# A change to a kernel

A Trainium2 kernel in raw Bass for eight cores. Each change is traced through the code before it is run; then its result is given, and at the end why.

## The inputs

From the reference program:

~~~python
kernel_name = 'mk_sandwich_d1_jaxref_1024_717a54'
~~~

The reference program's inputs, by name, type and shape, before any split over the cores:

~~~text
L0_attn_x: float32 [8, 4096, 1024]
L0_attn_norm1_w: float32 [1024]
L0_attn_norm1_b: float32 [1024]
L0_attn_gate_w: float32 [1024, 2048]
L0_attn_gate_b: float32 [2048]
L0_attn_state_w: float32 [1024, 1024]
L0_attn_state_b: float32 [1024]
L0_attn_out_w: float32 [1024, 1024]
L0_attn_out_b: float32 [1024]
L0_attn_norm2_w: float32 [1024]
L0_attn_norm2_b: float32 [1024]
L0_attn_mlp_w1: float32 [1024, 4096]
L0_attn_mlp_b1: float32 [4096]
L0_attn_mlp_w2: float32 [4096, 1024]
L0_attn_mlp_b2: float32 [1024]
L0_ffn_router_w: float32 [1024, 8]
L0_ffn_router_b: float32 [8]
L0_ffn_sw1: float32 [1024, 2048]
L0_ffn_sb1: float32 [2048]
L0_ffn_sw2: float32 [2048, 1024]
L0_ffn_sb2: float32 [1024]
L0_ffn_rw1: float32 [8, 1024, 2048]
L0_ffn_rb1: float32 [8, 2048]
L0_ffn_rw2: float32 [8, 2048, 1024]
L0_ffn_rb2: float32 [8, 1024]
~~~

## The kernel

This version passes the check below. Parts that the changes do not touch are left out, as marked.

~~~python
import numpy as np
from contextlib import ExitStack
import concourse.bass as bass
import concourse.mybir as mybir
from concourse.bass_utils import run_bass_kernel_spmd
F32 = mybir.dt.float32
BF16 = mybir.dt.bfloat16
I32 = mybir.dt.int32
AF = mybir.ActivationFunctionType
ALU = mybir.AluOpType
AX = mybir.AxisListType
D = 1024
DC = 8
TT = 512
TC = 4
HM = 4096
HF = 2048
# ... lines 18 to 41 stand in the diff
    dx = nc.dram_tensor("x", [S, D], F32, kind="ExternalInput")
    dy = nc.dram_tensor("y", [S, D], F32, kind="ExternalOutput")
# ... lines 44 to 57 left out
    d_id = nc.dram_tensor("ident_f32", [128, 128], F32, kind="ExternalInput")
    d_bconst = nc.dram_tensor("bconst", [128, 512], BF16, kind="ExternalInput")
    d_slot0 = nc.dram_tensor("slot0", [NSL, 2], I32, kind="ExternalInput")
# ... lines 61 to 67 stand in the diff
    ec1 = [nc.dram_tensor(f"ec1{h}", [NE * 128, 8192], BF16, kind="Internal") for h in "ab"]
    ec2 = [nc.dram_tensor(f"ec2{h}", [NE * 128, 8192], BF16, kind="Internal") for h in "ab"]
    sc1 = nc.dram_tensor("sc1", [128, 8 * HF], BF16, kind="Internal")
    sc2 = nc.dram_tensor("sc2", [128, 16 * D], BF16, kind="Internal")
    yd = nc.dram_tensor("yd", [NT, 128, 4096], BF16, kind="Internal")
    x1d = nc.dram_tensor("x1d", [S, D], F32, kind="Internal")
# ... lines 74 to 78 left out
    sb = lambda n, s, d=F32: ctx.enter_context(nc.sbuf_tensor(n, s, d))
    ident = sb("ident", [128, 128])
    bconst = sb("bconst_s", [128, 512], BF16)
    identb, tri, ones128 = bconst[:, 0:128], bconst[:, 128:256], bconst[:, 256:384]
    ones_b = bconst[0:1, 256:384]
    iotas = sb("iotas_s", [128, 64])
    IO_E, IO_E4, IO_P, IO_J = 0, 8, 16, 20
    rowsb = sb("rowsb", [1, 2048 + 16], BF16)
    rb2all = sb("rb2all", [NE + 1, 1024], BF16)
    w2kT = sb("w2kT", [NE + 1, S], BF16)
    routw = sb("routw", [128, 64], BF16)
    colsb = sb("colsb", [128, 128])
    CB_STATE, CB_GATE, CB_MLP1, CB_SB1 = 0, 8, 24, 56
# ... lines 92 to 95 left out
    hcol = sb("hcol", [128, 16])
    stx = sb("stx", [128, 48])
# ... lines 98 to 103 stand in the diff
    r01 = sb("r01", [128, 8])
    rr = sb("rr", [128, 4])
# ... lines 106 to 113 left out
    tmp = sb("tmp", [128, 32])
    w2k = sb("w2k", [128, 32])
    mb = sb("mb", [128, 32], BF16)
    runb = sb("runb", [128, 8])
# ... lines 118 to 134 left out
    at = lambda n, off, s, d=F32: nc.alloc_sbuf_tensor_at(n, s, d, offset=A0 + off * K)
    GW = at("GW", 0, [128, 16384], BF16)
    STW = at("STW", 32, [128, 8192], BF16)
    X0 = [at("X0a", 48, [128, 4096]), at("X0b", 64, [128, 4096])]
    Ftn = at("Ftn", 80, [128, 4096])
# ... lines 140 to 144 left out
    DR = [at(f"DR{i}", 144 + 2 * i, [128, 512]) for i in range(2)]
    Bys = [at(f"Bys{i}", 152 + 8 * i, [128, 4096], BF16) for i in range(2)]
# ... lines 147 to 160 stand in the diff
           [at("EW1ba", 48, [128, 8192], BF16), at("EW1bb", 64, [128, 8192], BF16)]]
    EW2 = [[at("EW2aa", 32, [128, 8192], BF16), at("EW2ab", 112, [128, 8192], BF16)],
# ... lines 163 to 165 left out
    RB = [at(f"RB{i}", 148 + i, [128, 16]) for i in range(2)]
    HE = [at(f"HE{i}", 152 + 8 * i, [128, 16 * GT], BF16) for i in range(2)]
# ... lines 168 to 170 left out
    HS = [at("HS0", 32, [128, 8192], BF16), at("HS1", 112, [128, 8192], BF16)]
    AC = [at(f"AC{i}", 80 + 4 * i, [128, D]) for i in range(4)]
# ... lines 173 to 186 stand in the diff
        c_pt0 c_pt1 c_pt2 c_xg0 c_xg1 c_w10a c_w10b c_w11a c_w11b c_w20a c_w20b c_w21a c_w21b
        c_f1a c_f1b c_f2a c_f2b
# ... lines 189 to 191 left out
    sm = {n: ctx.enter_context(nc.semaphore(n)) for n in names}
# ... lines 193 to 197 left out
    rows_t = lambda d, t: d.ap()[t * TT:(t + 1) * TT, :].rearrange("(tc p) f -> p tc f", p=128)
    fold = lambda buf: buf[:, :].rearrange("p (tc f) -> p tc f", f=D)
    chunk = lambda d, c: d.ap()[c * 128:(c + 1) * 128, :]
    on = lambda ap: bass.IndirectOffsetOnAxis(ap=ap, axis=0)
# ... lines 202 to 213 stand in the diff
    convs = [(ec[h].ap()[e * 128:(e + 1) * 128, :].rearrange("p (c n) -> p c n", n=1024),
              kcn(dw["rw1"].ap()[e], 0, h * 1024, 1024) if ec is ec1 else kcn(dw["rw2"].ap()[e], h * 1024, 0, 1024))
             for e in range(NE) for ec in (ec1, ec2) for h in range(2)]
# ... lines 217 to 221 left out
    def sync_program(q):
        q.dma_start(ident[:, :], d_id.ap()).then_inc(sm["c_id"], 16)
        q.dma_start(fold(X0[0]), rows_t(dx, 0)).then_inc(c_x[0], 16)
# ... lines 225 to 231 left out
        q.dma_start(Bys[0][:, 0:2 * D].bitcast(F32), dw["state_b"].ap()).then_inc(sm["c_sb"], 16)
        q.dma_start(sld.ap(), d_slot0.ap()).then_inc(sm["c_sl0"], 16)
        for t in range(NT):
            if t + 2 < NT:
                q.wait_ge(sm["v_tn"], t + 1)
                q.dma_start(fold(X0[t % 2]), rows_t(dx, t + 2)).then_inc(c_x[t % 2], 16)
            else:
                q.wait_ge(sm["v_tn"], t + 1)
                q.dma_start(fold(M[t % 2]), rows_t(dx, t % 2)).then_inc(sm[f"c_m{t % 2}"], 16)
            if t >= 1:
                q.wait_ge(sm["v_scan"], 8 * t)
# ... lines 243 to 303 stand in the diff
                q.wait_ge(sm["p_sh"], 16 * (t - 1))
            q.dma_start(XL[t % 2][:, :], xtd.ap()[t]).then_inc(sm[f"c_xl{t % 2}"], 16)
# ... lines 306 to 343 left out
    def gpsimd_program(g):
        def cast(i):
            dst, source = convs[i]
            g.dma_start(dst, source).then_inc(sm[f"c_cv{i // 4}"], 16)
# ... lines 348 to 365 left out
        for t in range(NT - 1):
            g.wait_ge(sm["p_state"], 16 * t + 1)
            if t < 2:
                for i in range(9 * t, 9 * t + 9):
                    src, k0, n0 = man[i]
                    g.dma_start(wcache.ap()[i].rearrange("p (c n) -> p c n", n=512),
                                kcn(dw[src].ap(), k0, n0, 512)).then_inc(sm["c_rc"], 16)
# ... lines 373 to 377 left out
        def scatter_ids(t):
            g.wait_ge(sm["v_idx"], t + 1)
            for n in range(TC * t, TC * t + TC):
                for i in range(2):
# ... lines 382 to 395 stand in the diff
        bound = g.to_reg(NE * 128 - 1)
        g.wait_ge(sm["c_sca"], 16 * 8 * NT)
# ... lines 398 to 417 left out
        def load_first(j, h):
# ... lines 419 to 425 stand in the diff
        def load_second(j, h):
            if j < 2:
                g.wait_ge(sm["v_tn4"], NT)
                g.wait_ge(sm["c_x1"], 16 * NT)
# ... lines 430 to 475 left out
    def tensor_program(pe):
        def piece(kind, t, i):
            g = RIDX[(kind, t, i)]
            pe.wait_ge(sm[f"c_r{g % NR}"], 16 * (g // NR + 1))
            return RS[g % NR]
# ... lines 481 to 515 left out
        def state(t, fo):
# ... lines 517 to 521 left out
            for which in range(2):
# ... lines 523 to 528 left out
                for kc in range(DC):
                    c0 = kc * 1024 + fo * 128
                    ins = pe.matmul(BK(4 + (2 * fo + which) % 4), STW[:, c0:c0 + 128],
# ... lines 532 to 605 stand in the diff
            pe.wait_ge(sm["v_fin"], 4 * (t + 1))
            for tc in range(TC):
                for kc in range(DC):
                    pe.matmul(BK(3)[:, tc * 8:tc * 8 + 8], xT[:, kc * 512 + tc * 128: kc * 512 + (tc + 1) * 128],
                              routw[:, kc * 8:(kc + 1) * 8], start=(kc == 0), stop=False)
                ins = pe.matmul(BK(3)[:, tc * 8:tc * 8 + 8], ones_b, rowsb[0:1, 2048:2048 + 8],
# ... lines 612 to 632 stand in the diff
        for fc in range(DC):
            tr1(0, fc)
        for t in range(NT):
# ... lines 636 to 642 left out
            for fo in range(8):
# ... lines 644 to 646 left out
                    tr1(t + 1, 5 + 2 * fo)
# ... lines 648 to 675 stand in the diff
        weights_t(NT - 1)
        tensor_experts(pe)
        tensor_shared(pe)
    def tensor_experts(pe):
        def transposed(j):
# ... lines 681 to 684 left out
            for q in range(2):
                if j >= 1:
                    pe.wait_ge(sm["a_he"], 16 * (j - 1) + 13 + q)
                for kk in range(4):
                    for h in range(2):
                        ins = pe.transpose(BKB(q)[:, kk * GT + h * 128:kk * GT + (h + 1) * 128],
# ... lines 691 to 734 left out
    def tensor_shared(pe):
# ... lines 736 to 749 left out
        for t in range(NT):
# ... lines 751 to 753 left out
            for tc in range(TC):
                for fh in range(2):
                    n = 8 * t + 2 * tc + fh
                    bk = 4 + n % 4
# ... lines 758 to 762 left out
                    pe.matmul(BK(bk), w2kT[:, t * TT + tc * 128:t * TT + (tc + 1) * 128],
                              rb2all[:, fh * 512:(fh + 1) * 512], start=False, stop=True).then_inc(sm["p_sw2"], 1)
    def scalar_program(s):
        def xnf(t, fc):
            s.wait_ge(sm["p_tr1"], 8 * t + fc + 1)
            s.activation(XNF[:, fc * 512:(fc + 1) * 512], BK(fc % 4), AF.Identity,
                         scale=colsb[:, CB_N1W + fc:CB_N1W + fc + 1],
                         bias=colsb[:, CB_N1B + fc:CB_N1B + fc + 1]).then_inc(sm["a_xnf"], 1)
# ... lines 771 to 785 stand in the diff
            xnf(0, fc)
        for t in range(NT):
            for fo in range(8):
                s.wait_ge(sm["p_gate"], 16 * t + fo + 1)
                s.activation(BK(fo % 4), BK(fo % 4), AF.Silu,
                             bias=colsb[:, CB_GATE + fo:CB_GATE + fo + 1]).then_inc(sm["a_silu"], 1)
            for fo in range(8):
                s.wait_ge(sm["p_gate"], 16 * t + 8 + fo + 1)
                s.activation(Bgg[:, fo * 512:(fo + 1) * 512], BK(fo % 4), AF.Silu,
                             bias=colsb[:, CB_GATE + 8 + fo:CB_GATE + 8 + fo + 1]).then_inc(sm["a_gg"], 1)
# ... lines 796 to 798 left out
            else:
                s.wait_ge(sm["v_scan"], 8 * t)
            s.activation(dtmp[:, :], BK(7), AF.Exp, bias=bbar[:, 0:1])
            s.drain()
            s.activation(drep[:, :], dtmp[:, :], AF.Ln, bias=1.0).then_inc(sm["a_ds"], 1)
            s.drain()
            s.activation(darep[:, :], drep[:, :], AF.Exp, scale=-1.0).then_inc(sm["a_da"], 1)
            if t + 1 < NT:
                s.wait_ge(sm["v_xg"], 8 * (t + 1))
# ... lines 808 to 828 stand in the diff
            if j >= 2:
                s.wait_ge(sm["p_e2"], 4 * (j - 1))
            for hc in range(16):
                s.wait_ge(sm["p_e1"], 16 * j + hc + 1)
                s.activation(HE[par][:, hc * GT:(hc + 1) * GT], BK(hc % 4)[:, 0:GT], AF.Gelu,
                             bias=RB[par][:, hc:hc + 1]).then_inc(sm["a_he"], 1)
        for t in range(NT):
            for hc in range(16):
                s.wait_ge(sm["p_sh"], 16 * t + hc + 1)
# ... lines 838 to 843 left out
    def vector_program(v):
        def newton(dst, var, n):
            v.tensor_scalar(nv[:, 0:n], var, EPS, None, ALU.add)
            v.drain()
            v.tensor_scalar(ni[:, 0:n], nv[:, 0:n].bitcast(I32), 1, None, ALU.logical_shift_right)
            v.drain()
            v.tensor_scalar(dst.bitcast(I32), ni[:, 0:n], -1.0, 1597463007.0, ALU.mult, ALU.add)
            v.drain()
            for _ in range(3):
                v.scalar_tensor_tensor(nt_[:, 0:n], dst, -0.5, dst, ALU.mult, ALU.mult)
                v.drain()
                v.tensor_tensor(nt_[:, 0:n], nt_[:, 0:n], nv[:, 0:n], ALU.mult)
                v.drain()
                v.scalar_tensor_tensor(dst, nt_[:, 0:n], 1.5, dst, ALU.add, ALU.mult)
                v.drain()
        def stats(src, st, mv):
            for tc in range(TC):
                for h in range(2):
                    v.bn_stats(st[:, tc * 12 + 6 * h: tc * 12 + 6 * h + 6],
                               src[:, tc * 1024 + 512 * h: tc * 1024 + 512 * (h + 1)])
            v.drain()
            aggregate(st, mv)
        def aggregate(st, mv):
            for tc in range(TC):
                v.bn_aggr(mv[:, tc * 2:tc * 2 + 2], st[:, tc * 12:tc * 12 + 12])
            v.drain()
        def normed(dst, src, mean, scale):
            for tc in range(TC):
                ins = v.tensor_scalar(dst[:, tc * 1024:(tc + 1) * 1024], src[:, tc * 1024:(tc + 1) * 1024],
                                      mean[tc], scale[tc], ALU.subtract, ALU.mult)
            return ins
        cols4 = lambda buf, c0, step=1: [buf[:, c0 + step * tc:c0 + step * tc + 1] for tc in range(TC)]
# ... lines 876 to 900 left out
        def normed0(t):
            if t >= 1:
                v.wait_ge(sm["p_tr1"], 8 * t)
            normed(Ftn, X0[t % 2], cols4(mean0, TC * t), cols4(r01, 4 * (t % 2))).then_inc(sm["v_tn"], 1)
        def to_bf16(t, fc):
# ... lines 906 to 966 stand in the diff
        v.memset(rb2all[:, :], 0.0)
# ... lines 968 to 972 left out
        for fc in range(DC):
            to_bf16(0, fc)
        for t in range(NT):
# ... lines 976 to 997 left out
            if t + 2 < NT:
# ... lines 999 to 1004 stand in the diff
                    if t >= 2:
# ... lines 1006 to 1011 stand in the diff
                                       ALU.add, ALU.mult).then_inc(sm["v_u"], 1)
                v.wait_ge(sm["p_state"], 16 * t + 2 * fo + 2)
                v.drain()
                v.scalar_tensor_tensor(DR[fo % 2][:, :], BK(4 + (2 * fo + 1) % 4), bias, UR[fo % 2][:, :],
                                       ALU.add, ALU.mult).then_inc(sm["v_dbu"], 1)
# ... lines 1017 to 1022 left out
                v.tensor_tensor_scan(Bys[par][:, fo * 512:(fo + 1) * 512], darep[:, :], DR[fo % 2][:, :], init,
                                     ALU.mult, ALU.add).then_inc(sm["v_scan"], 1)
            v.drain()
# ... lines 1026 to 1048 stand in the diff
        vector_tables(v)
        vector_experts(v)
        vector_shared(v, newton)
    def vector_routing(v):
        g3 = lambda buf: buf[:, 0:32].rearrange("p (c e) -> p c e", e=NE)
        per_c = lambda buf, c0: buf[:, c0:c0 + TC].unsqueeze(2).to_broadcast([128, TC, NE])
        per_e = lambda buf, c0: buf[:, c0:c0 + NE].unsqueeze(1).to_broadcast([128, TC, NE])
# ... lines 1056 to 1066 left out
        def logits_max(t):
            lg = BK(3)[:, 0:32].rearrange("p (c e) -> p c e", e=NE)
            v.wait_ge(sm["p_rt"], t + 1)
            v.reduce_max(smr[:, 0:4], lg, axis=AX.X)
            v.drain()
            v.tensor_tensor(g3(px), lg, per_c(smr, 0), ALU.subtract).then_inc(sm["v_sub"], 1)
        def routed(t):
            w1c = wts[:, TC * t:TC * t + TC]
            w2c = wts[:, NCH + TC * t:NCH + TC * t + TC]
            v.wait_ge(sm["a_exp"], t + 1)
            v.reduce_sum(smr[:, 4:8], g3(px), axis=AX.X)
            v.drain()
            v.reciprocal(smr[:, 8:12], smr[:, 4:8])
            v.drain()
            v.tensor_tensor(g3(px), g3(px), per_c(smr, 8), ALU.mult)
            v.drain()
            first_of_max(px, w1c, tmp, oh1)
            v.scalar_tensor_tensor(px[:, :], oh1[:, :], -2.0, px[:, :], ALU.mult, ALU.add)
            v.drain()
            first_of_max(px, w2c, tmp, oh2)
            v.tensor_tensor(mb[:, :], oh1[:, :], oh2[:, :], ALU.add).then_inc(sm["v_mb"], 1)
            if t >= 1:
                v.wait_ge(sm["p_wt"], t)
            v.tensor_tensor(g3(w2k), g3(oh1), w1c.unsqueeze(2).to_broadcast([128, TC, NE]), ALU.mult)
            v.tensor_tensor(g3(tmp), g3(oh2), w2c.unsqueeze(2).to_broadcast([128, TC, NE]), ALU.mult)
# ... lines 1092 to 1102 stand in the diff
            v.reduce_sum(smr[:, 16:20], g3(oh1), axis=AX.X)
            v.reduce_sum(smr[:, 20:24], g3(oh2), axis=AX.X)
            v.drain()
            v.tensor_copy(ridx[:, TC * t:TC * t + TC], smr[:, 16:20])
            v.tensor_copy(ridx[:, NCH + TC * t:NCH + TC * t + TC], smr[:, 20:24]).then_inc(sm["v_idx"], 1)
# ... lines 1108 to 1252 left out
def kernel(**inputs):
    S = inputs["L0_attn_x"].shape[1]
# ... lines 1255 to 1260 left out
~~~

## The check

Each version is built for the chip and then run in the instruction-level simulator with its race detector on. The run must end, and the outputs must be finite and agree with the reference within bounds. A version can fail by a data race, a semaphore race, a deadlock, NaN or inf, wrong values, a read of memory that it has not written, or a refusal by the build. The simulator fills memory that was never written with NaN and refuses most reads of bytes that still belong to an earlier tile.

## Change 1, to the kernel above

~~~diff
--- before.py
+++ after.py
@@ -18,24 +18,28 @@
 NE = 8
 EPS = 1e-5
 GT = 256
-NR = 5
+NR = 4
 FAR = 1 << 20
 def _ring_pieces():
     man = [("out_w", 0, nh * 512) for nh in range(2)]
     man += [("mlp_w1", 0, q * 512) for q in range(8)]
     man += [("mlp_w2", kq * 1024, fh * 512) for fh in range(2) for kq in range(4)]
     return man
-def _ring_order(NT):
+def _ring_order(NP):
     order = [("out", 0, nh) for nh in range(2)]
-    for t in range(NT):
-        order += [("mlp1", t, q) for q in range(8)]
-        if t + 1 < NT:
-            order += [("out", t + 1, nh) for nh in range(2)]
-        order += [("mlp2", t, i) for i in range(8)]
+    for p in range(NP):
+        order += [("mlp1", p, q) for q in range(4)]
+        order += [("mlp2", p, i) for i in (0, 1, 4, 5)]
+        order += [("mlp1", p, q) for q in (4, 5)]
+        if p + 1 < NP:
+            order += [("out", p + 1, nh) for nh in range(2)]
+        order += [("mlp1", p, q) for q in (6, 7)]
+        order += [("mlp2", p, i) for i in (2, 3, 6, 7)]
     return order
 def build(S):
     NT = S // TT
     NCH = S // 128
+    NP = NT // 2
     NG = (2 * S) // GT + NE - 1
     NSL = NE * S + NG * GT
     nc = bass.Bass("TRN2", target_bir_lowering=False)
@@ -61,7 +65,7 @@
     d_pairs = nc.dram_tensor("pairs", [128, 4 * NCH], I32, kind="ExternalInput")
     d_iota = nc.dram_tensor("iotas", [128, 64], F32, kind="ExternalInput")
     man = _ring_pieces()
-    ring = _ring_order(NT)
+    ring = _ring_order(NP)
     RIDX = {k: g for g, k in enumerate(ring)}
     NPIECE = len(man)
     wcache = nc.dram_tensor("wcache", [NPIECE, 128, 4096], BF16, kind="Internal")
@@ -98,6 +102,11 @@
     sta = sb("sta", [128, 48])
     mvx = sb("mvx", [128, 8])
     mva = sb("mva", [128, 8])
+    stb = sb("stb", [128, 48])
+    sty = sb("sty", [128, 48])
+    stz = sb("stz", [128, 48])
+    mvb = sb("mvb", [128, 8])
+    rn = [sb(f"rn{i}", [128, 4]) for i in range(2)]
     mean0 = sb("mean0", [128, NCH])
     r0 = sb("r0", [128, NCH])
     r1 = sb("r1", [128, 4])
@@ -147,14 +156,16 @@
     drep = at("drep", 168, [128, 512])
     darep = at("darep", 170, [128, 512])
     dtmp = at("dtmp", 172, [128, 512])
-    RS = [at(f"RS{i}", 8 * i if i < 4 else 112, [128, 4096], BF16) for i in range(NR)]
+    RS = [at(f"RS{i}", 8 * i, [128, 4096], BF16) for i in range(NR)]
     H1 = [at("H1a", 32, [128, 8192], BF16), at("H1b", 136, [128, 8192], BF16)]
-    M = [at("M0", 48, [128, 4096]), at("M1", 64, [128, 4096])]
-    XB = at("XB", 96, [128, 4096])
-    x2T = at("x2T", 120, [128, 4096], BF16)
+    M = [at(f"M{i}", o, [128, 4096]) for i, o in enumerate((48, 64, 96, 152))]
+    Ftn2 = at("Ftn2", 80, [128, 4096])
+    XB = [at("XB", 80, [128, 4096]), at("XBz", 48, [128, 4096])]
+    x2T = [at("x2Ta", 112, [128, 4096], BF16), at("x2Tb", 120, [128, 4096], BF16)]
     xT = at("xT", 128, [128, 4096], BF16)
-    ysL = [at(f"ysL{i}", 152 + 8 * i, [128, 4096], BF16) for i in range(2)]
     tn4 = at("tn4", 168, [128, 4096], BF16)
+    ys0 = [at("ys0a", 152, [128, 4096], BF16), at("ys0b", 112, [128, 4096], BF16)]
+    ysn = [at("ysna", 128, [128, 4096], BF16), at("ysnb", 168, [128, 4096], BF16)]
     t3 = at("t3", 152, [128, NG * 8])
     t4 = at("t4", 154, [128, NG * 8])
     EW1 = [[at("EW1aa", 0, [128, 8192], BF16), at("EW1ab", 16, [128, 8192], BF16)],
@@ -173,14 +184,16 @@
     XR = [at(f"XR{i}", 96 + 4 * i, [128, D]) for i in range(3)]
     GA = [at(f"GA{i}", o, [128, D]) for i, o in enumerate((108, 128, 132, 136, 140, 144, 168, 172))]
     XL = [at("XL0", 160, [128, 4096], BF16), at("XL1", 152, [128, 4096], BF16)]
-    h1 = lambda c, o0, o1: H1[c // 16][:, (c % 16) * 512 + o0:(c % 16) * 512 + o1]
+    h1 = lambda side, c, o0, o1: H1[side][:, (c % 16) * 512 + o0:(c % 16) * 512 + o1]
+    xb = lambda t: XB[1] if t == NT - 1 else XB[0]
+    ysl = lambda t: ys0[t] if t < 2 else ysn[t % 2]
     psum = ctx.enter_context(nc.psum_tensor("pall", [128, 4096], F32))
     BK = lambda i: psum[:, 512 * i:512 * (i + 1)]
     BKB = lambda i: psum[:, 512 * i:512 * (i + 1)].bitcast(BF16)
     names = """c_id c_col c_qb c_qgb c_sl0 c_g0 c_g1 c_g2 c_g3 c_s0 c_s1 c_x0 c_x1l c_ys0 c_ys1
-        c_rc c_r0 c_r1 c_r2 c_r3 c_r4 c_m0 c_m1 c_xb c_yl0 c_yl1 c_x1 c_xn c_xt c_sca c_sb
+        c_rc c_r0 c_r1 c_r2 c_r3 c_m0 c_m1 c_m2 c_m3 c_xb c_xbz c_yl0 c_yl1 c_x1 c_xn c_xt c_sca c_sb
         c_cv0 c_cv1 c_cv2 c_cv3 c_cv4 c_cv5 c_cv6 c_cv7 c_cv8
-        p_tr1 p_gate p_delta p_state p_out p_tr2 p_h1 p_m2k p_mlp p_tr3 p_rt p_rank p_wt
+        p_tr1 p_gate p_delta p_state p_out p_tr2 p_h1 p_mlp p_tr3 p_rt p_rank p_wt
         a_xnf a_silu a_gg a_ds a_da a_x2 a_h1 a_exp a_wt
         v_bbar v_wbar v_tn v_xnb v_xg v_u v_dbu v_scan v_mid v_tn2 v_bout v_x1 v_tn4 v_fin
         v_sub v_mb v_w2k v_idx v_one v_tab0 v_tab
@@ -202,12 +215,12 @@
     kcn = lambda d, r0_, c0, n: d[r0_:r0_ + 1024, c0:c0 + n].rearrange("(c p) n -> p c n", p=128)
     PNO = {"out": 0, "mlp1": 2, "mlp2": 10}
     def piece_used(g):
-        kind, t, i = ring[g]
+        kind, p, i = ring[g]
         if kind == "out":
-            return sm["p_out"], 8 * t + 4 * i + 4
+            return sm["p_out"], 16 * p + 8 + 4 * i + 4
         if kind == "mlp1":
-            return sm["p_h1"], 32 * t + 4 * i + 4
-        return sm["p_m2k"], 8 * t + i + 1
+            return sm["p_h1"], 64 * p + 8 * i + 8
+        return sm["p_mlp"], 32 * p + 16 * (i % 4 // 2) + 8 + 4 * (i // 4) + 4
     cols = [(CB_STATE, "state_b_c", 8), (CB_GATE, "gate_b_c", 16), (CB_MLP1, "mlp_b1_c", 32), (CB_SB1, "sb1_c", 16),
             (CB_N1W, "n1w_c", 8), (CB_N1B, "n1b_c", 8), (CB_N2W, "n2w_c", 8), (CB_N2B, "n2b_c", 8)]
     NQB, NCOL, NQGB = 16 * 3, 16 * len(cols), 16 * 6
@@ -243,61 +256,81 @@
                 q.dma_start(yd.ap()[t - 1], Bys[(t - 1) % 2][:, :]).then_inc(sm[f"c_ys{(t - 1) % 2}"], 16)
         q.wait_ge(sm["c_ys0"], 16 * (NT // 2))
         q.wait_ge(sm["v_xg"], 8 * (NT - 1) + 1)
-        q.dma_start(ysL[0][:, :], yd.ap()[0]).then_inc(sm["c_yl0"], 16)
+        q.dma_start(ysl(0)[:, :], yd.ap()[0]).then_inc(sm["c_yl0"], 16)
         q.wait_ge(sm["c_rc"], 16 * NPIECE)
-        for g, (kind, t, i) in enumerate(ring):
+        for g, (kind, p, i) in enumerate(ring):
             if g == 0:
                 q.wait_ge(sm["p_gate"], 16 * NT)
-            elif g == NR - 1:
-                q.wait_ge(sm["p_delta"], NT)
             if g >= NR:
                 q.wait_ge(*piece_used(g - NR))
             q.dma_start(RS[g % NR][:, :], wcache.ap()[PNO[kind] + i]).then_inc(sm[f"c_r{g % NR}"], 16)
-            if g == NR - 1:
-                q.wait_ge(sm["v_xg"], 8 * NT)
-                q.dma_start(fold(XB), rows_t(dx, 0)).then_inc(sm["c_xb"], 16)
-            elif g == NR + 1:
-                q.wait_ge(sm["v_scan"], 8 * NT)
-                q.dma_start(yd.ap()[NT - 1], Bys[1][:, :]).then_inc(sm["c_ys1"], 16)
-                q.wait_ge(sm["c_ys1"], 16 * (NT // 2))
-                q.dma_start(ysL[1][:, :], yd.ap()[1]).then_inc(sm["c_yl1"], 16)
+            if g == 1:
+                q.wait_ge(sm["p_delta"], NT)
+                q.wait_ge(sm["c_ys1"], 16)
+                q.dma_start(ysl(1)[:, :], yd.ap()[1]).then_inc(sm["c_yl1"], 16)
             if g >= NR:
                 moves(q, *ring[g - NR])
         sync_last(q)
-    def moves(q, kind, t, i):
-        if kind == "out" and i == 1 and t >= 1 and t + 1 < NT:
-            q.wait_ge(sm["p_out"], 8 * t + 8)
-            q.dma_start(ysL[(t + 1) % 2][:, :], yd.ap()[t + 1]).then_inc(sm[f"c_yl{(t + 1) % 2}"], 16)
-        if kind == "mlp1" and t >= 1 and i == 2:
-            leave_x1(q, t - 1)
-        if kind == "mlp1" and t >= 1 and i == 4:
-            leave_norm(q, t - 1)
-        if kind == "mlp1" and t >= 1 and i == 7:
-            leave_xt(q, t - 1)
+    def moves(q, kind, p, i):
+        a, b = 2 * p, 2 * p + 1
+        if kind == "mlp1" and i == 0 and p == 0:
+            q.wait_ge(sm["v_scan"], 8 * NT)
+            q.dma_start(yd.ap()[NT - 1], Bys[1][:, :]).then_inc(sm["c_ys1"], 16)
+            q.wait_ge(sm["v_xg"], 8 * NT)
+            q.dma_start(fold(M[2]), rows_t(dx, 2)).then_inc(sm["c_m2"], 16)
+            q.wait_ge(sm["c_ys1"], 16 * (NT // 2))
+            q.wait_ge(sm["p_out"], 8)
+            q.dma_start(fold(M[3]), rows_t(dx, 3)).then_inc(sm["c_m3"], 16)
+        if kind == "mlp1" and i == 0 and p >= 1:
+            leave_x1(q, a - 2)
+        if kind == "mlp1" and i == 1 and p >= 1:
+            leave_norm(q, a - 2)
+        if kind == "mlp1" and i == 3:
+            if p >= 1:
+                leave_xt(q, a - 2)
+                leave_x1(q, b - 2)
+                leave_norm(q, b - 2)
+                leave_xt(q, b - 2)
+            if p + 1 < NP:
+                if p >= 1:
+                    q.wait_ge(sm["c_xn"], 16 * a)
+                    q.wait_ge(sm["p_tr3"], 4 * a)
+                q.dma_start(ysl(b + 2)[:, :], yd.ap()[b + 2]).then_inc(sm["c_yl1"], 16)
+                if p >= 1:
+                    q.wait_ge(sm["c_xt"], 16 * a)
+                    q.wait_ge(sm["p_rt"], a)
+                q.dma_start(ysl(a + 2)[:, :], yd.ap()[a + 2]).then_inc(sm["c_yl0"], 16)
+        if kind == "mlp1" and i == 7:
+            if p + 1 < NP:
+                q.wait_ge(sm["p_tr2"], 8 * (b + 3))
+            q.dma_start(fold(xb(a)), rows_t(dx, a)).then_inc(sm["c_xb"], 16)
+            if p + 1 == NP:
+                q.dma_start(fold(xb(b)), rows_t(dx, b)).then_inc(sm["c_xbz"], 16)
     def leave_x1(q, t):
         q.wait_ge(sm["v_x1"], t + 1)
-        q.dma_start(rows_t(x1d, t), fold(XB)).then_inc(sm["c_x1"], 16)
-        if t + 2 < NT:
-            q.dma_start(fold(M[t % 2]), rows_t(dx, t + 2)).then_inc(sm[f"c_m{t % 2}"], 16)
+        q.dma_start(rows_t(x1d, t), fold(xb(t))).then_inc(sm["c_x1"], 16)
+        if t + 4 < NT:
+            q.dma_start(fold(M[t % 4]), rows_t(dx, t + 4)).then_inc(sm[f"c_m{t % 4}"], 16)
     def leave_norm(q, t):
         q.wait_ge(sm["v_tn4"], t + 1)
         q.dma_start(rows_t(xnd, t), fold(tn4)).then_inc(sm["c_xn"], 16)
-        if t + 1 < NT:
+        if t % 2 == 0 and t + 2 < NT:
             q.wait_ge(sm["c_x1"], 16 * (t + 1))
-            q.dma_start(fold(XB), rows_t(dx, t + 1)).then_inc(sm["c_xb"], 16)
+            q.dma_start(fold(xb(t + 1)), rows_t(dx, t + 1)).then_inc(sm["c_xb"], 16)
     def leave_xt(q, t):
         q.wait_ge(sm["v_fin"], 4 * (t + 1))
         q.dma_start(xtd.ap()[t], xT[:, :]).then_inc(sm["c_xt"], 16)
     def sync_last(q):
         q.wait_ge(sm["c_cv0"], 64)
-        q.wait_ge(sm["p_mlp"], 8 * NT)
+        q.wait_ge(sm["p_mlp"], 32 * NP)
         for h in range(2):
             q.dma_start(EW1[0][h][:, :], ec1[h].ap()[0:128, :]).then_inc(c_f1[h], 16)
         for h in range(2):
             q.dma_start(EW2[0][h][:, :], ec2[h].ap()[0:128, :]).then_inc(c_f2[h], 16)
-        leave_x1(q, NT - 1)
-        leave_norm(q, NT - 1)
-        leave_xt(q, NT - 1)
+        for t in (NT - 2, NT - 1):
+            leave_x1(q, t)
+            leave_norm(q, t)
+            leave_xt(q, t)
         q.wait_ge(sm["c_xt"], 16 * NT)
         def load_tile(t):
             if t >= 2:
@@ -382,14 +415,18 @@
                     k = i * NCH + n
                     g.indirect_dma_start(out=sld.ap(), out_offset=on(ridx[:, k:k + 1]),
                                          in_=pairs[:, 2 * k:2 * k + 2], in_offset=None).then_inc(sm["c_sca"], 16)
-        for t in range(NT):
-            g.wait_ge(sm["p_h1"], 32 * t + 16)
-            cast(15 + 2 * t)
-            cast(16 + 2 * t)
-            if t == 0:
-                cast(31)
-            if t >= 1:
-                scatter_ids(t - 1)
+        for p in range(NP):
+            for k in range(4):
+                g.wait_ge(sm["p_h1"], 64 * p + 16 * k + 8)
+                if 4 * p + k < 15:
+                    cast(15 + 4 * p + k)
+                if p == 0 and k in (1, 3):
+                    cast(30 + k // 2)
+                if p >= 1 and k == 2:
+                    scatter_ids(2 * p - 2)
+            if p >= 1:
+                scatter_ids(2 * p - 1)
+        scatter_ids(NT - 2)
         scatter_ids(NT - 1)
         gpsimd_experts(g, cast)
     def gpsimd_experts(g, cast):
@@ -419,7 +456,8 @@
             if j >= 2:
                 g.wait_ge(sm["p_e1"], 16 * (j - 2) + 8 * (h + 1))
             else:
-                g.wait_ge(sm["v_x1"], NT)
+                g.wait_ge(sm["v_tn4"], NT)
+                g.wait_ge(sm["c_x1"], 16 * NT)
             g.indirect_dma_start(out=EW1[j % 2][h][:, :], out_offset=None, in_=ec1[h].ap(),
                                  in_offset=on(widx[:, j:j + 1]),
                                  bounds_check=bound, oob_is_err=False).then_inc(c_w1[j % 2][h], 16)
@@ -532,74 +570,83 @@
                                     (Bgg if which else Bxg)[:, kc * 512:(kc + 1) * 512],
                                     start=(kc == 0), stop=(kc == DC - 1))
                 ins.then_inc(sm["p_state"], 1)
-        def out(t):
-            pe.wait_ge(sm[f"c_yl{t % 2}"], 16 * (t // 2 + 1))
+        def out(p, side):
+            t = 2 * p + side
+            pe.wait_ge(sm[f"c_yl{side}"], 16 * (p + 1))
             for nh in range(2):
-                ws = piece("out", t, nh)
+                ws = piece("out", p, nh)
                 for tc in range(TC):
                     n = 4 * nh + tc
                     if n >= 2:
                         pe.wait_ge(sm["v_mid"], 8 * t + n - 2 + 1)
                     elif t == 0:
                         pe.wait_ge(sm["a_gg"], 8 * NT)
-                    elif n == 0:
-                        pe.wait_ge(sm["a_x2"], 8 * t)
-                        if t >= 3:
-                            pe.wait_ge(sm["a_wt"], t - 2)
-                    elif t >= 2:
-                        pe.wait_ge(sm["v_sub"], t - 1)
+                    elif side == 1:
+                        pe.wait_ge(sm["v_mid"], 8 * t - 1 + n)
+                    elif p >= 2:
+                        pe.wait_ge(sm["v_fin"], 4 * t - 8)
                     for kc in range(DC):
-                        pe.matmul(BK(2 + n % 2), ysL[t % 2][:, kc * 512 + tc * 128: kc * 512 + (tc + 1) * 128],
+                        pe.matmul(BK(2 + n % 2), ysl(t)[:, kc * 512 + tc * 128: kc * 512 + (tc + 1) * 128],
                                   ws[:, kc * 512:(kc + 1) * 512], start=(kc == 0), stop=False)
                     pe.matmul(BK(2 + n % 2), ones_b, rowsb[0:1, nh * 512:(nh + 1) * 512],
                               start=False, stop=True).then_inc(sm["p_out"], 1)
         def tr2(t):
             pe.wait_ge(sm["v_tn2"], t + 1)
+            if t >= 2:
+                pe.wait_ge(sm["a_h1"], 32 * (t - t % 2))
             if t >= 1:
-                pe.wait_ge(sm["a_h1"], 32 * t)
+                pe.wait_ge(sm["a_x2"], 8 * t)
             for fc in range(DC):
                 if fc >= 3:
                     pe.wait_ge(sm["a_x2"], 8 * t + fc - 3 + 1)
                 for tcj in range(TC):
                     ins = pe.transpose(BK(fc % 3)[:, tcj * 128:(tcj + 1) * 128],
-                                       Ftn[:, tcj * 1024 + fc * 128: tcj * 1024 + (fc + 1) * 128], ident[:, :])
+                                       Ftn2[:, tcj * 1024 + fc * 128: tcj * 1024 + (fc + 1) * 128], ident[:, :])
                 ins.then_inc(sm["p_tr2"], 1)
-        def mlp1(t, q):
-            ws = piece("mlp1", t, q)
-            if q == 0:
-                pe.wait_ge(sm["a_x2"], 8 * (t + 1))
-            for fl in range(4):
-                hc = 4 * q + fl
-                if hc >= 2:
-                    pe.wait_ge(sm["a_h1"], 32 * t + hc - 2 + 1)
-                for kc in range(DC):
-                    ins = pe.matmul(BK(hc % 2), ws[:, kc * 512 + fl * 128:kc * 512 + (fl + 1) * 128],
-                                    x2T[:, kc * 512:(kc + 1) * 512], start=(kc == 0), stop=(kc == DC - 1))
-                ins.then_inc(sm["p_h1"], 1)
-        def mlp2(t, fh):
-            if fh == 0:
-                pe.wait_ge(sm["a_h1"], 32 * (t + 1))
-                if t >= 1:
-                    pe.wait_ge(sm["v_fin"], 4 * t)
-            for kq in range(4):
-                ws = piece("mlp2", t, 4 * fh + kq)
-                for tc in range(TC):
-                    if fh == 1 and kq == 0:
-                        pe.wait_ge(sm["v_bout"], 8 * t + tc + 1)
-                    for k in range(8):
-                        ins = pe.matmul(BK(4 + tc), h1(8 * kq + k, tc * 128, (tc + 1) * 128),
-                                        ws[:, k * 512:(k + 1) * 512], start=(kq == 0 and k == 0), stop=False)
-                ins.then_inc(sm["p_m2k"], 1)
+        def mlp1(p, q):
+            ws = piece("mlp1", p, q)
+            for side in range(2):
+                if q == 0:
+                    pe.wait_ge(sm["a_x2"], 16 * p + 8 * (side + 1))
+                for fl in range(4):
+                    n = 64 * p + 8 * q + 4 * side + fl
+                    if n >= 2:
+                        pe.wait_ge(sm["a_h1"], n - 1)
+                    for kc in range(DC):
+                        ins = pe.matmul(BK(n % 2), ws[:, kc * 512 + fl * 128:kc * 512 + (fl + 1) * 128],
+                                        x2T[side][:, kc * 512:(kc + 1) * 512], start=(kc == 0), stop=(kc == DC - 1))
+                    ins.then_inc(sm["p_h1"], 1)
+        def mlp2(p, hh, side, fh):
+            bank = 0 if p == NP - 1 and hh == 1 and side == 1 and fh == 1 else 4
+            ws = [piece("mlp2", p, 4 * fh + 2 * hh + k) for k in range(2)]
+            pe.wait_ge(sm["a_h1"], 64 * p + 32 * hh + 28 + 4 * side)
             for tc in range(TC):
-                pe.matmul(BK(4 + tc), ones_b, rowsb[0:1, 1024 + fh * 512:1024 + (fh + 1) * 512],
-                          start=False, stop=True).then_inc(sm["p_mlp"], 1)
+                n = 32 * p + 16 * hh + 8 * side + 4 * fh + tc
+                if bank == 4 and n >= 4:
+                    pe.wait_ge(sm["v_bout"], n - 3)
+                if bank == 4 and n % 16 == 0 and p >= 1:
+                    pe.wait_ge(sm["v_fin"], 4 * (2 * p - 1))
+                if bank == 4 and n % 32 == 16 and p >= 1:
+                    pe.wait_ge(sm["a_wt"], 2 * p)
+                for k in range(16):
+                    last = hh == 0 and k == 15
+                    ins = pe.matmul(BK(bank + tc), h1(side, k, tc * 128, (tc + 1) * 128),
+                                    ws[k // 8][:, (k % 8) * 512:(k % 8 + 1) * 512], start=(k == 0), stop=last)
+                if hh == 1:
+                    ins = pe.matmul(BK(bank + tc), ones_b, rowsb[0:1, 1024 + fh * 512:1024 + (fh + 1) * 512],
+                                    start=False, stop=True)
+                ins.then_inc(sm["p_mlp"], 1)
         def tr3(t):
+            bank = 4 * (1 - t % 2)
             pe.wait_ge(sm["v_tn4"], t + 1)
+            pe.wait_ge(sm["v_bout"], 16 * (t + 1 + (1 - t % 2)))
+            if t % 2:
+                pe.wait_ge(sm["v_sub"], t)
             for i in range(4):
                 for fc in (2 * i, 2 * i + 1):
                     for tcj in range(TC):
                         o = (fc % 2) * 512 + tcj * 128
-                        ins = pe.transpose(BKB(4 + i)[:, o:o + 128],
+                        ins = pe.transpose(BKB(bank + i)[:, o:o + 128],
                                            tn4[:, tcj * 1024 + fc * 128: tcj * 1024 + (fc + 1) * 128], identb)
                 ins.then_inc(sm["p_tr3"], 1)
         def router(t):
@@ -612,21 +659,20 @@
                                 start=False, stop=True)
             ins.then_inc(sm["p_rt"], 1)
         def rank(t):
+            bk = 4 if t % 2 else 2
             pe.wait_ge(sm["v_mb"], t + 1)
             for c in range(TC):
                 for b in range(c):
-                    pe.matmul(BK(3)[:, c * 8:c * 8 + 8], ones128, mb[:, b * 8:b * 8 + 8], start=(b == 0), stop=False)
-                pe.matmul(BK(3)[:, c * 8:c * 8 + 8], tri, mb[:, c * 8:c * 8 + 8], start=(c == 0), stop=True)
+                    pe.matmul(BK(bk)[:, c * 8:c * 8 + 8], ones128, mb[:, b * 8:b * 8 + 8], start=(b == 0), stop=False)
+                pe.matmul(BK(bk)[:, c * 8:c * 8 + 8], tri, mb[:, c * 8:c * 8 + 8], start=(c == 0), stop=True)
             for c in range(TC):
-                ins = pe.matmul(BK(3)[:, 32:40], ones128, mb[:, c * 8:c * 8 + 8], start=(c == 0), stop=(c == TC - 1))
+                ins = pe.matmul(BK(bk)[:, 32:40], ones128, mb[:, c * 8:c * 8 + 8], start=(c == 0), stop=(c == TC - 1))
             ins.then_inc(sm["p_rank"], 1)
         def weights_t(t):
+            bk = 5 if t % 2 else 1
             pe.wait_ge(sm["v_w2k"], t + 1)
-            pe.wait_ge(sm["a_x2"], 8 * min(t + 3, NT))
-            if t >= 1:
-                pe.wait_ge(sm["a_wt"], t)
             for tc in range(TC):
-                ins = pe.transpose(BK(2)[0:8, tc * 128:(tc + 1) * 128], w2k[:, tc * 8:tc * 8 + 8], ident[:, :])
+                ins = pe.transpose(BK(bk)[0:8, tc * 128:(tc + 1) * 128], w2k[:, tc * 8:tc * 8 + 8], ident[:, :])
             ins.then_inc(sm["p_wt"], 1)
         pe.wait_ge(sm["c_id"], 16)
         pe.wait_ge(sm["v_tn"], 1)
@@ -648,28 +694,53 @@
                 if not more and fo == 3:
                     pe.wait_ge(sm["c_qb"], NQB)
                     pe.wait_ge(sm["c_qgb"], NQGB)
-                    out(0)
+                    out(0, 0)
+                    out(0, 1)
         tr2(0)
-        for t in range(NT):
-            for q in range(5):
-                mlp1(t, q)
-            if t >= 1:
-                tr3(t - 1)
-            mlp1(t, 5)
-            mlp1(t, 6)
-            if t >= 1:
-                router(t - 1)
-            mlp1(t, 7)
-            if t + 1 < NT:
-                out(t + 1)
-            mlp2(t, 0)
-            if t >= 1:
-                rank(t - 1)
-            if t + 1 < NT:
-                tr2(t + 1)
-            mlp2(t, 1)
-            if t >= 1:
-                weights_t(t - 1)
+        tr2(1)
+        for p in range(NP):
+            pa, pb, na, nb = 2 * p - 2, 2 * p - 1, 2 * p + 2, 2 * p + 3
+            mlp1(p, 0)
+            mlp1(p, 1)
+            if p >= 1:
+                tr3(pa)
+            mlp1(p, 2)
+            if p >= 1:
+                router(pa)
+            mlp1(p, 3)
+            mlp2(p, 0, 0, 0)
+            if p >= 1:
+                tr3(pb)
+            mlp2(p, 0, 0, 1)
+            if p >= 1:
+                router(pb)
+            mlp2(p, 0, 1, 0)
+            if p >= 1:
+                rank(pa)
+                weights_t(pa)
+            mlp2(p, 0, 1, 1)
+            mlp1(p, 4)
+            mlp1(p, 5)
+            if p >= 1:
+                rank(pb)
+                weights_t(pb)
+            if p + 1 < NP:
+                out(p + 1, 0)
+                out(p + 1, 1)
+            mlp1(p, 6)
+            mlp1(p, 7)
+            mlp2(p, 1, 0, 0)
+            if p + 1 < NP:
+                tr2(na)
+            mlp2(p, 1, 0, 1)
+            if p + 1 < NP:
+                tr2(nb)
+            mlp2(p, 1, 1, 0)
+            mlp2(p, 1, 1, 1)
+        tr3(NT - 2)
+        router(NT - 2)
+        rank(NT - 2)
+        weights_t(NT - 2)
         tr3(NT - 1)
         router(NT - 1)
         rank(NT - 1)
@@ -771,15 +842,26 @@
         def to_x2(t):
             for fc in range(DC):
                 s.wait_ge(sm["p_tr2"], 8 * t + fc + 1)
-                s.activation(x2T[:, fc * 512:(fc + 1) * 512], BK(fc % 3), AF.Identity,
+                s.activation(x2T[t % 2][:, fc * 512:(fc + 1) * 512], BK(fc % 3), AF.Identity,
                              scale=colsb[:, CB_N2W + fc:CB_N2W + fc + 1],
                              bias=colsb[:, CB_N2B + fc:CB_N2B + fc + 1]).then_inc(sm["a_x2"], 1)
+        def gelus(p, q):
+            for side in range(2):
+                for fl in range(4):
+                    n = 64 * p + 8 * q + 4 * side + fl
+                    hc = 4 * q + fl
+                    if n == 4:
+                        s.wait_ge(sm["v_scan"], 8 * NT)
+                    s.wait_ge(sm["p_h1"], n + 1)
+                    s.activation(h1(side, hc, 0, 512), BK(n % 2), AF.Gelu,
+                                 bias=colsb[:, CB_MLP1 + hc:CB_MLP1 + hc + 1]).then_inc(sm["a_h1"], 1)
         def exp_logits(t):
             s.wait_ge(sm["v_sub"], t + 1)
             s.activation(px[:, :], px[:, :], AF.Exp).then_inc(sm["a_exp"], 1)
         def keep_weights(t):
             s.wait_ge(sm["p_wt"], t + 1)
-            s.activation(w2kT[0:8, t * TT:(t + 1) * TT], BK(2)[0:8, :], AF.Identity).then_inc(sm["a_wt"], 1)
+            s.activation(w2kT[0:8, t * TT:(t + 1) * TT], BK(5 if t % 2 else 1)[0:8, :],
+                         AF.Identity).then_inc(sm["a_wt"], 1)
         s.wait_ge(sm["c_col"], NCOL)
         s.wait_ge(sm["v_one"], 1)
         for fc in range(DC):
@@ -808,21 +890,26 @@
                 for fc in range(DC):
                     xnf(t + 1, fc)
         to_x2(0)
-        for t in range(NT):
-            for hc in range(32):
-                if t == 0 and hc == 16:
-                    s.wait_ge(sm["v_scan"], 8 * NT)
-                s.wait_ge(sm["p_h1"], 32 * t + hc + 1)
-                s.activation(h1(hc, 0, 512), BK(hc % 2), AF.Gelu,
-                             bias=colsb[:, CB_MLP1 + hc:CB_MLP1 + hc + 1]).then_inc(sm["a_h1"], 1)
-            if t >= 1:
-                exp_logits(t - 1)
-            if t + 1 < NT:
-                to_x2(t + 1)
-            if t >= 1:
-                keep_weights(t - 1)
-        exp_logits(NT - 1)
-        keep_weights(NT - 1)
+        to_x2(1)
+        for p in range(NP):
+            for q in range(4):
+                gelus(p, q)
+            if p >= 1:
+                exp_logits(2 * p - 2)
+                exp_logits(2 * p - 1)
+                keep_weights(2 * p - 2)
+            for q in range(4, 6):
+                gelus(p, q)
+            if p >= 1:
+                keep_weights(2 * p - 1)
+            for q in range(6, 8):
+                gelus(p, q)
+            if p + 1 < NP:
+                to_x2(2 * p + 2)
+                to_x2(2 * p + 3)
+        for t in (NT - 2, NT - 1):
+            exp_logits(t)
+            keep_weights(t)
         for j in range(NG):
             par = j % 2
             s.wait_ge(sm[f"c_rb{par}"], 16 * (j // 2 + 1))
@@ -906,61 +993,72 @@
             v.wait_ge(sm["a_xnf"], 8 * t + fc + 1)
             v.tensor_copy(Bxn[:, fc * 512:(fc + 1) * 512], XNF[:, fc * 512:(fc + 1) * 512]).then_inc(sm["v_xnb"], 1)
         def residual(t):
-            v.wait_ge(sm[f"c_m{t % 2}"], 16 * (t // 2 + 1))
-            normed(M[t % 2], M[t % 2], cols4(mean0, TC * t), cols4(r0, TC * t))
+            v.wait_ge(sm[f"c_m{t % 4}"], 16 * (t // 4 + 1))
+            normed(M[t % 4], M[t % 4], cols4(mean0, TC * t), cols4(r0, TC * t))
             v.drain()
         def after_out(t):
-            m = M[t % 2]
+            m, st, mv = M[t % 4], (sta, stb)[t % 2], (mva, mvb)[t % 2]
             for n in range(8):
                 nh, tc = n // 4, n % 4
                 o = tc * 1024 + nh * 512
                 v.wait_ge(sm["p_out"], 8 * t + n + 1)
                 v.tensor_tensor(m[:, o:o + 512], BK(2 + n % 2), m[:, o:o + 512], ALU.add).then_inc(sm["v_mid"], 1)
                 v.drain()
-                v.bn_stats(sta[:, tc * 12 + 6 * nh:tc * 12 + 6 * nh + 6], m[:, o:o + 512])
-            v.drain()
-            aggregate(sta, mva)
-            newton(rr[:, :], mva[:, 1:8:2], 4)
+                v.bn_stats(st[:, tc * 12 + 6 * nh:tc * 12 + 6 * nh + 6], m[:, o:o + 512])
+            v.drain()
+            aggregate(st, mv)
+            newton(rn[t % 2][:, :], mv[:, 1:8:2], 4)
+        def normed2(t):
             if t >= 1:
                 v.wait_ge(sm["p_tr2"], 8 * t)
             else:
                 v.wait_ge(sm["p_tr1"], 8 * NT)
-            normed(Ftn, m, cols4(mva, 0, 2), cols4(rr, 0)).then_inc(sm["v_tn2"], 1)
-        def after_mlp(t, fh):
-            m = M[t % 2]
+            if t % 2 == 0 and t >= 2:
+                v.wait_ge(sm["c_x1"], 16 * (t - 2))
+            normed(Ftn2, M[t % 4], cols4((mva, mvb)[t % 2], 0, 2), cols4(rn[t % 2], 0)).then_inc(sm["v_tn2"], 1)
+        def after_mlp(p, hh, side, fh):
+            t = 2 * p + side
+            m, st = M[t % 4], (stx, sty)[side]
+            bank = 0 if p == NP - 1 and hh == 1 and side == 1 and fh == 1 else 4
             for tc in range(TC):
                 o = tc * 1024 + fh * 512
-                v.wait_ge(sm["p_mlp"], 8 * t + 4 * fh + tc + 1)
-                v.tensor_tensor(m[:, o:o + 512], BK(4 + tc), m[:, o:o + 512], ALU.add).then_inc(sm["v_bout"], 1)
-            v.drain()
-            for tc in range(TC):
-                o = tc * 1024 + fh * 512
-                v.bn_stats(stx[:, tc * 12 + 6 * fh:tc * 12 + 6 * fh + 6], m[:, o:o + 512])
-            v.drain()
+                v.wait_ge(sm["p_mlp"], 32 * p + 16 * hh + 8 * side + 4 * fh + tc + 1)
+                v.tensor_tensor(m[:, o:o + 512], BK(bank + tc), m[:, o:o + 512], ALU.add).then_inc(sm["v_bout"], 1)
+            v.drain()
+            if hh == 1:
+                for tc in range(TC):
+                    o = tc * 1024 + fh * 512
+                    v.bn_stats(st[:, tc * 12 + 6 * fh:tc * 12 + 6 * fh + 6], m[:, o:o + 512])
+                v.drain()
         def leave(t):
-            m = M[t % 2]
-            aggregate(stx, mvx)
+            m, x1 = M[t % 4], xb(t)
+            aggregate((stx, sty)[t % 2], mvx)
             newton(rr[:, :], mvx[:, 1:8:2], 4)
             normed(m, m, cols4(mvx, 0, 2), cols4(rr, 0))
             v.drain()
-            v.wait_ge(sm["c_xb"], 16 * (t + 1))
+            if t == NT - 1:
+                v.wait_ge(sm["c_xbz"], 16)
+            else:
+                v.wait_ge(sm["c_xb"], 16 * (t + 1))
             for tc in range(TC):
-                ins = v.tensor_tensor(XB[:, tc * 1024:(tc + 1) * 1024], XB[:, tc * 1024:(tc + 1) * 1024],
+                ins = v.tensor_tensor(x1[:, tc * 1024:(tc + 1) * 1024], x1[:, tc * 1024:(tc + 1) * 1024],
                                       m[:, tc * 1024:(tc + 1) * 1024], ALU.add)
             ins.then_inc(sm["v_x1"], 1)
             v.drain()
-            stats(XB, sta, mva)
-            newton(rr[:, :], mva[:, 1:8:2], 4)
+            stats(x1, stz, mvx)
+            newton(rr[:, :], mvx[:, 1:8:2], 4)
             if t >= 1:
                 v.wait_ge(sm["c_xn"], 16 * t)
                 v.wait_ge(sm["p_tr3"], 4 * t)
-            normed(tn4, XB, cols4(mva, 0, 2), cols4(rr, 0)).then_inc(sm["v_tn4"], 1)
+            normed(tn4, x1, cols4(mvx, 0, 2), cols4(rr, 0)).then_inc(sm["v_tn4"], 1)
+        def to_xt(t):
             if t >= 1:
                 v.wait_ge(sm["c_xt"], 16 * t)
                 v.wait_ge(sm["p_rt"], t)
+            bank = 4 * (1 - t % 2)
             for i in range(4):
                 v.wait_ge(sm["p_tr3"], 4 * t + i + 1)
-                v.tensor_copy(xT[:, i * 1024:(i + 1) * 1024], BKB(4 + i)).then_inc(sm["v_fin"], 1)
+                v.tensor_copy(xT[:, i * 1024:(i + 1) * 1024], BKB(bank + i)).then_inc(sm["v_fin"], 1)
             v.drain()
         logits_max, routed, ranked = vector_routing(v)
         v.memset(w2kT[:, :], 1.0)
@@ -999,6 +1097,7 @@
                 stats0(t + 2)
             if t == NT - 1:
                 residual(0)
+                residual(1)
             for fo in range(8):
                 if fo == 0:
                     v.wait_ge(sm["a_ds"], t + 1)
@@ -1006,6 +1105,8 @@
                         v.wait_ge(sm[f"c_ys{par}"], 16 * (t // 2))
                 if fo == 4 and t == NT - 1:
                     after_out(0)
+                    normed2(0)
+                    after_out(1)
                 bias = colsb[:, CB_STATE + fo:CB_STATE + fo + 1]
                 v.wait_ge(sm["p_state"], 16 * t + 2 * fo + 1)
                 v.scalar_tensor_tensor(UR[fo % 2][:, :], BK(4 + (2 * fo) % 4), bias, drep[:, :],
@@ -1026,23 +1127,51 @@
             if t + 1 < NT:
                 v.tensor_copy(hcol[:, par * 8:par * 8 + 8], Bys[par][:, 511:4096:512])
                 v.drain()
-        for t in range(NT):
-            if t >= 1:
-                after_mlp(t - 1, 1)
-                leave(t - 1)
-            if t + 1 < NT:
-                residual(t + 1)
-            if t >= 1:
-                logits_max(t - 1)
-            if t + 1 < NT:
-                after_out(t + 1)
-            if t >= 1:
-                routed(t - 1)
-            after_mlp(t, 0)
-            if t >= 1:
-                ranked(t - 1)
-        after_mlp(NT - 1, 1)
+        normed2(1)
+        for p in range(NP):
+            a, b, pa, pb = 2 * p, 2 * p + 1, 2 * p - 2, 2 * p - 1
+            if p >= 1:
+                to_xt(pa)
+                leave(pb)
+                logits_max(pa)
+            after_mlp(p, 0, 0, 0)
+            if p >= 1:
+                routed(pa)
+                to_xt(pb)
+            after_mlp(p, 0, 0, 1)
+            if p >= 1:
+                logits_max(pb)
+            after_mlp(p, 0, 1, 0)
+            if p >= 1:
+                ranked(pa)
+                routed(pb)
+            after_mlp(p, 0, 1, 1)
+            if p + 1 < NP:
+                residual(a + 2)
+                residual(b + 2)
+            if p >= 1:
+                ranked(pb)
+            if p + 1 < NP:
+                after_out(a + 2)
+                normed2(a + 2)
+                after_out(b + 2)
+            after_mlp(p, 1, 0, 0)
+            if p + 1 < NP:
+                normed2(b + 2)
+            after_mlp(p, 1, 0, 1)
+            if p + 1 < NP:
+                after_mlp(p, 1, 1, 0)
+                leave(a)
+            else:
+                leave(a)
+                after_mlp(p, 1, 1, 0)
+            after_mlp(p, 1, 1, 1)
+        to_xt(NT - 2)
         leave(NT - 1)
+        logits_max(NT - 2)
+        routed(NT - 2)
+        ranked(NT - 2)
+        to_xt(NT - 1)
         logits_max(NT - 1)
         routed(NT - 1)
         ranked(NT - 1)
@@ -1092,11 +1221,12 @@
             v.drain()
             v.tensor_tensor(w2k[:, :], w2k[:, :], tmp[:, :], ALU.add).then_inc(sm["v_w2k"], 1)
         def ranked(t):
+            bk = BK(4 if t % 2 else 2)
             v.wait_ge(sm["p_rank"], t + 1)
             v.drain()
-            v.tensor_tensor(g3(tmp), BK(3)[:, 0:32].rearrange("p (c e) -> p c e", e=NE), per_e(runb, 0), ALU.add)
-            v.drain()
-            v.tensor_tensor(runb[:, :], BK(3)[:, 32:40], runb[:, :], ALU.add)
+            v.tensor_tensor(g3(tmp), bk[:, 0:32].rearrange("p (c e) -> p c e", e=NE), per_e(runb, 0), ALU.add)
+            v.drain()
+            v.tensor_tensor(runb[:, :], bk[:, 32:40], runb[:, :], ALU.add)
             v.tensor_tensor(oh1[:, :], oh1[:, :], tmp[:, :], ALU.mult)
             v.tensor_tensor(oh2[:, :], oh2[:, :], tmp[:, :], ALU.mult)
             v.drain()
~~~

### Trace

1. Hunks in order.
- Constants and ring: `NR` 5 to 4; the ring runs over pairs of tiles; `NP = NT // 2`.
- New statistics tiles `stb sty stz mvb rn`, each small.
- Layout: four `M` (48, 64, 96, 152), `Ftn2` and `XB` at 80, `XBz` at 48, `x2T` at 112/120, `ys0` at 152/112, `ysn` at 128/168.
- Semaphores: `c_r4` and `p_m2k` go; `c_m2 c_m3 c_xbz` come.
- `piece_used`, the sync ring loop, `moves`, the `leave_*` functions, `sync_last`.
- gpsimd casts and scatters; `load_first` waits `v_tn4` and `c_x1`.
- PE: `out`, `tr2`, `mlp1`, `mlp2`, `tr3`, `rank`, `weights_t` and their order; banks 0-7.
- Scalar: `gelus`, `to_x2`, `keep_weights`.
- Vector: `after_out`, `normed2`, `after_mlp`, `leave`, `to_xt`, their order, and `ranked` on bank 2 or 4.

2. Tile count. Old casts `15 + 2t`, `16 + 2t` plus 31 cover conversions 15 to 31 when NT = 8, so NP = 4. New casts: `4p + k < 15` gives 15..29, and p = 0 adds 30 (k=1) and 31 (k=3). The set is complete.

3. Ring. g0,1 are out; g2-5 mlp1 0-3; g6-9 mlp2 0,1,4,5; g10,11 mlp1 4,5; g12,13 out; g14,15 mlp1 6,7; g16-19 mlp2 2,3,6,7. Does any PE call need more than four live pieces? `mlp2` with hh=0 visits sides and halves over 0,1,4,5, exactly four. Piece 0 is released at p_mlp = 32p+12, which is the end of (hh 0, side 1, fh 0): `8 + 4*0 + 4`. g10 waits for that and PE reaches `mlp1(p, 4)` after it. Piece 7 at g19 is issued before `moves` for mlp1 7 blocks on `p_tr2`, so `mlp2(p,1,0,1)` has its weights. No cycle here.

4. Blocking in `moves` for mlp1 3, p >= 1: it waits `v_fin`, `c_xn`, `p_tr3` and `p_rt` for the previous pair. PE reaches `tr3(pb)` and `router(pb)` with pieces already issued (mlp2 0,1,4,5). No cycle; the `ysn` loads over `tn4` and `xT` follow `c_xn 16a` with `p_tr3 4a`, and `c_xt 16a` with `p_rt a`.

5. Early loads. `ys0[1]` at 112 waits `p_delta NT`, the old wait for RS4 at that address. `c_ys1 >= 16` is not ambiguous: store 3 is issued after `v_scan` 32, and the scan of tile 3 itself waits `c_ys1` 16. `M[3]` at 152 waits `c_ys1` 64 and `p_out` 8, covering Bys1 and `ys0[0]`. `XB` over `Ftn2` waits `p_tr2 8*(b+3)`. These close.

6. Banks 2 and 3 in `out`. For side 1, n=0 waits `v_mid` 8t-1, the read of the other tile's n=6; n=1 waits 8t. For n >= 2 it waits 8t+n-1. So when PE leaves `out(p+1, 1)`, only reads up to n=5 of tile nb are known done: n=7 waited `v_mid` 8nb+6. The reads of n=6 (bank 2) and n=7 (bank 3) may be outstanding. What guards bank 2 next?

7. First bank 2 writer after that, p=0: `out(1,1)` (tile 3), `mlp1(0,6)`, `mlp1(0,7)`, `mlp2(0,1,0,0)`, then `tr2(2)`. `tr2` writes `BK(fc % 3)`; fc=2 writes bank 2. Its waits before fc=3 are `v_tn2 >= 3`, `a_h1 >= 64`, `a_x2 >= 16`.
- `v_tn2` 3 comes from `normed2(a + 2)`, which vector runs before `after_out(b + 2)`. The tile 3 reads come after that increment.
- `a_h1` 64 comes from scalar gelus, which wait only `p_h1` (and `v_scan` once).
- `a_x2` 16 is older still.
- `mlp2(0,1,0,0)` has n = 16..19 and waits `v_bout` n-3 = 13..16. Those come from `after_mlp(0,0,...)`, placed before `after_out(a + 2)` in vector's order.
- The pieces for mlp1 6,7 and mlp2 2,3 wait PE counts only; no `moves` between them waits `v_mid`.

So nothing orders vector's `v.tensor_tensor(m[:, o:o + 512], BK(2 + n % 2), ...)` at tile 3, n=6, before the transpose into bank 2. The wait that would imply it, `v_bout` 17, is in `mlp2(0,1,0,1)`, issued after `tr2(na)`. The Trainium skill's PSUM page states that TensorE writing a bank and quadrant that VectorE reads must be semaphore-guarded, by bank. This suspicion stays open and is a fault.

8. Is the same hole present at the first pair? `out(0,1)` is followed by states fo=4..7 of tile 7. Vector runs `after_out(1)` before its fo=4 work, and the state banks 4-7 recycle through vector's `v_u`/`v_dbu` work; the exact state waits are left out. This case is not needed for the finding.

9. Banks 0-3 in `tr3(pb)`, p=1, tile 1: bank = 0. It follows `mlp2(1,0,0,0)`, which waits `a_h1` 64+28 = 92. `mlp1(1,3)` ended with n=95 waiting `a_h1` 94, so gelus of n=94 (bank 0) and n=95 (bank 1) may still be reading. `tr3(1)` waits `v_tn4` 2, `v_bout` 32 and `v_sub` 1. All are vector events: `after_mlp(0, 1, 1, 1)`, `leave(pb)` and `logits_max(pa)`, none depending on those gelus, since `exp_logits(pa)` on scalar comes after them and vector waits `a_exp` only in `routed(pa)`, later than all three. So `BKB(0)` and `BKB(1)` are overwritten with no ordering against scalar's last two reads. A second fault of the same kind.

10. Remaining places. `out(p+1, 0)` n=0 onto bank 2 after `rank(pa)`: PE's `rank(pb)` waits `v_mb` from `routed(pb)`, which vector issues after `ranked(pa)`, so it closes. `after_mlp` at p=3 uses bank 0 for the last quarter, matching `mlp2`. `tr3(NT-2)` waits `v_bout` 16*8 = 128, the total 32*NP, so it can be met. H1 reuse by gelus of q=4 follows PE order through `p_h1`.

11. Weighing. No deadlock shows in the printed waits, and the new operands keep the legal engines and memories. Two PSUM reuses lack a wait: bank 2 in `tr2(na)` against `after_out(nb)` from p=0, and banks 0-1 in `tr3(pb)` against the last gelus from p=1. Both code paths are fully printed. The first is met earlier. Timing may keep the values right, since matmuls lie between, but a detector that follows ordering should report it. The forecast is a data race on PSUM.

Verdict before the run: it fails with a data race (chance of passing: 10 in 100).

### Result

The version failed with a data race.

~~~text
PsumBankConflict: PSUM bank conflict (core 0): Activation READ(pall) and the earlier PE WRITE(pall) both use PSUM bank 0, partitions 0-31, and nothing orders them: the earlier instruction is PE instruction #2578 and engine Activation is only synchronized with PE instructions through #2572.
Prior Instruction I-4782 :  PE Matmult out=[dt.float32@pall_set:[[4096, 128], [1, 512]]] in=[dt.bfloat16@x2Ta_74_set+512:[[4096, 128], [1, 512]], dt.bfloat16@RS2_63_set+512:[[4096, 128], [1, 128]]] start_tensor_calc=False stop_tensor_calc=False tile_size=(128, 128) tile_position=(0, 0) 
Current Instruction I-28576 : ACT Activation out=[dt.bfloat16@x2Tb_75_set+3072:[[4096, 128], [1, 512]]] in=[dt.float32@pall_set:[[4096, 128], [1, 512]], dt.float32@colsb_set+102:[[128, 128], [1, 1]], dt.float32@colsb_set+94:[[128, 128], [1, 1]], 0] func=ActivationFunctionType.Identity  update:S[a_x2]++1
~~~

## Trying a fix

The reader is `to_x2(1)`, fc=6: `x2Tb` plus 3072, bank 0. The earlier writer, PE #2578, is `mlp1(0, 0)`, side 0, kc=1, reading `x2Ta` and `RS2`; Activation knows PE only through #2572. `tr2(1)` leaves fc 5 to 7 in banks 2, 0, 1, yet side 0 waits `a_x2` 8. The changed `16 * p + 8 * (side + 1)` guards the operand, not the banks; 16p+16 guards both. The same slip stands elsewhere: steps 7 and 9; `mlp1(p, 4)` against `keep_weights(pa)`; `rank(pb)` and `weights_t(pb)` against `after_mlp(p, 0, 1, 1)`; the last pair's `mlp2(p, 1, 0, 0)` against `ranked(pb)`; `tr3(NT - 1)` against `ranked(NT - 2)` and `keep_weights(NT - 2)`. The last `XB` load also ignores the store of tile NT-3. Each of the PSUM reuses needs its reader's count before the first overwrite.

~~~diff
--- before.py
+++ after.py
@@ -304,4 +304,6 @@
             if p + 1 < NP:
                 q.wait_ge(sm["p_tr2"], 8 * (b + 3))
+            else:
+                q.wait_ge(sm["c_x1"], 16 * a)
             q.dma_start(fold(xb(a)), rows_t(dx, a)).then_inc(sm["c_xb"], 16)
             if p + 1 == NP:
@@ -593,4 +595,6 @@
         def tr2(t):
             pe.wait_ge(sm["v_tn2"], t + 1)
+            if t % 2 == 0:
+                pe.wait_ge(sm["v_mid"], 8 * (t + 2))
             if t >= 2:
                 pe.wait_ge(sm["a_h1"], 32 * (t - t % 2))
@@ -608,5 +612,7 @@
             for side in range(2):
                 if q == 0:
-                    pe.wait_ge(sm["a_x2"], 16 * p + 8 * (side + 1))
+                    pe.wait_ge(sm["a_x2"], 16 * p + 16)
+                if q == 4 and p >= 1:
+                    pe.wait_ge(sm["a_wt"], 2 * p - 1)
                 for fl in range(4):
                     n = 64 * p + 8 * q + 4 * side + fl
@@ -629,4 +635,5 @@
                 if bank == 4 and n % 32 == 16 and p >= 1:
                     pe.wait_ge(sm["a_wt"], 2 * p)
+                    pe.wait_ge(sm["v_idx"], 2 * p)
                 for k in range(16):
                     last = hh == 0 and k == 15
@@ -643,4 +650,8 @@
             if t % 2:
                 pe.wait_ge(sm["v_sub"], t)
+                pe.wait_ge(sm["a_h1"], 32 * min(t + 2, NT))
+            if t == NT - 1:
+                pe.wait_ge(sm["v_idx"], t)
+                pe.wait_ge(sm["a_wt"], t)
             for i in range(4):
                 for fc in (2 * i, 2 * i + 1):
@@ -661,4 +672,6 @@
         def rank(t):
             bk = 4 if t % 2 else 2
+            if t % 2:
+                pe.wait_ge(sm["v_bout"], 16 * min(t + 2, NT))
             pe.wait_ge(sm["v_mb"], t + 1)
             for c in range(TC):
~~~

Every new wait names a count that its engine reaches from work PE has already issued: `to_x2` needs only `p_tr2`, `after_out` only `p_out` and loaded tiles, and `ranked` only `p_rank`. The `min` with NT keeps the tail counts within their totals, so no cycle shows. The main risk is a further fault: the change moves many buffers, and several neighbours, such as the expert loads and the state waits, lie in lines left out. Chance of passing: 66 in 100.

The patched version passed the check.

The run confirms that the set of waits passes; no hunk was tried alone, and the patched version was not run on a chip. The patch cures the reported fault and gives up the overlap of `mlp1(p, 0)`, side 0, with the odd tile's last reads. The `c_x1` wait may be more order than needed: store and load share the sync queue, and within one ring a later write follows an earlier read. Nothing is ordered across DMA engines, though, so this holds only where each byte's read and write fall to the same engine.

## Why change 1 failed

The deciding rule, from the Trainium skill's PSUM page, is that a TensorE write and a ScalarE read must be guarded by bank and quadrant, whichever tile the data belongs to. The starting kernel's `8 * (t + 1)` covered every read of its single tile. With two tiles, the strongest `a_x2` wait before side 0 was 13, in `tr2(1)`. A chip would be harmed by PSUM_COLLISION, wrong reads or overwritten transposes.

The trace in hindsight. The forecast of a data race was right, by a different cause: the trace decided on step 7 and never tested `mlp1(p, 0)` against the previous `to_x2`. Step 11's "Two PSUM reuses lack a wait" is false: the reported one is a third, first in PE order, and the try's cause lists more. Step 5's "These close" rests on the `p_tr2` wait and leaves out the last pair's `XB` load, which does not have it. Step 7's counts hold (`v_bout` 17 comes after `tr2`); so do step 9's (gelus n = 94, 95 in banks 0, 1 against `tr3(1)`). The patched version closes both: `v_mid` 32 for tile 2, and `a_h1` 32 * 3 = 96 for tile 1. Neither was reported by a run. Step 8 rested on left-out state waits; the patched version's `v_mid` 16 in `tr2(0)` orders that case, whether or not it was needed.

To carry over. When a change processes two tiles before a consumer that reuses the same PSUM banks, check that, before each bank is first overwritten, some wait counts every read of that bank for both tiles, not just the reads of the tile whose data the consumer needs.
